# A change to a kernel

A Trainium2 kernel in raw Bass. Each change is traced through the code before it is run; then its result is given, and at the end why.

## The inputs

From the reference program:

~~~python
kernel_name = 'mk_xattn_seq_d2_seqx_r4_7a4cc7'
~~~

The reference program's inputs, by name, type and shape:

~~~text
x: float32 [2, 1024, 256]
ctx_768: float32 [2, 77, 192]
L0_xattn_wq1: float32 [256, 1024]
L0_xattn_wk1: float32 [256, 1024]
L0_xattn_wv1: float32 [256, 1024]
L0_xattn_wo1: float32 [1024, 256]
L0_xattn_bo1: float32 [256]
L0_xattn_wq2: float32 [256, 1024]
L0_xattn_wk2: float32 [192, 1024]
L0_xattn_wv2: float32 [192, 1024]
L0_xattn_wo2: float32 [1024, 256]
L0_xattn_bo2: float32 [256]
L0_xattn_w_ff1: float32 [256, 2048]
L0_xattn_b_ff1: float32 [2048]
L0_xattn_w_ff2: float32 [1024, 256]
L0_xattn_b_ff2: float32 [256]
L0_xattn_g1: float32 [256]
L0_xattn_b1: float32 [256]
L0_xattn_g2: float32 [256]
L0_xattn_b2: float32 [256]
L0_xattn_g3: float32 [256]
L0_xattn_b3: float32 [256]
L1_xattn_ln1_g: float32 [256]
L1_xattn_ln1_b: float32 [256]
L1_xattn_ln2_g: float32 [256]
L1_xattn_ln2_b: float32 [256]
L1_xattn_ln3_g: float32 [256]
L1_xattn_ln3_b: float32 [256]
L1_xattn_sa_wq: float32 [256, 1024]
L1_xattn_sa_wk: float32 [256, 1024]
L1_xattn_sa_wv: float32 [256, 1024]
L1_xattn_sa_wo: float32 [1024, 256]
L1_xattn_sa_bo: float32 [256]
L1_xattn_ca_wq: float32 [256, 1024]
L1_xattn_ca_wk: float32 [192, 1024]
L1_xattn_ca_wv: float32 [192, 1024]
L1_xattn_ca_wo: float32 [1024, 256]
L1_xattn_ca_bo: float32 [256]
L1_xattn_ff_w1: float32 [256, 2048]
L1_xattn_ff_b1: float32 [2048]
L1_xattn_ff_w2: float32 [1024, 256]
L1_xattn_ff_b2: float32 [256]
~~~

## The kernel

This version passes the check below. Parts that the changes do not touch are left out, as marked.

~~~python
import collections
from contextlib import ExitStack
import numpy as np
import concourse.bass as bass
from concourse import mybir
from concourse.alu_op_type import AluOpType as ALU
F32 = mybir.dt.float32
F16 = mybir.dt.float16
ACT = mybir.ActivationFunctionType
AX = mybir.AxisListType
P = 128
BATCH, TOKENS, DIM = 2, 1024, 256
# ... lines 13 to 19 left out
PAIRS = HEADS // 2
TILES = TOKENS // P
KC = DIM // P
BLK = 512
BLKS = TOKENS // BLK
# ... lines 25 to 30 left out
HALF = TILES // 2
KEY_STEPS = TILES // 2
# ... lines 33 to 35 left out
GROUPS = TILES // 2
# ... lines 37 to 41 left out
X_STEPS = X_TILES
X_ALL = BLKS * X_STEPS
X_RING, X_LAG = 4, 2
X_PARTS = [(i, h) for i in range(X_TILES) for h in range(X_HEADS)
           if h * CTX < i * X_STRIDE + X_ROWS and (h + 1) * CTX > i * X_STRIDE + (1 if i else 0)]
PEAK_GROUPS = [(0, 6), (6, 5), (11, 5)]
PEAKS_ROUND = 2 * (HALF * len(PEAK_GROUPS) + 1)
# ... lines 49 to 52 left out
def x_parts(j):
    half, i = divmod(j, X_TILES)
    out = []
    for n, (tile, h) in enumerate(X_PARTS):
        if tile == i:
            tiles = [t for t, other in X_PARTS if other == h]
            out.append((half * len(X_PARTS) + n, half * X_HEADS + h, tile == tiles[0], tile == tiles[-1]))
# ... lines 60 to 85 left out
X_LATER = [(HALF + t, g) for t in range(HALF) for g in range(len(PEAK_GROUPS))]
Step = collections.namedtuple("Step", "kind step par head ahead")
PEAK = ("max",)
HIGH = ("q", "k", "v", "merge", "ck", "cm", "cv")
def take(step):
    return Step("take", (step.kind, step.step), step.par, step.head, step.ahead)
# ... lines 92 to 97 left out
SCORE_RING, PEAK_RING, HIGH_RING = 2, 2, 1
MOVES = 12
def queries(par, ahead):
    return [Step("q", b, par, 0, ahead) for b in range(BLKS)]
def key_blocks(par, ahead):
    return [Step("k", b, par, 0, ahead) for b in range(BLKS)]
def values(par, ahead):
    return [Step("v", b, par, 0, ahead) for b in range(2)]
def maxima(par, head):
    first = [Step("arrive", 0, par, 0, 0)] if head == 0 else []
    tiles = [[Step("max", (t, h), par, head, 0) for h in range(BLKS)] for t in range(TILES)]
    tiles[0] = first + tiles[0]
    for half in range(2):
# ... lines 111 to 120 stand in the diff
    return [Step("polish" if s in polished(unit) else "refine", s, par, head, 0)]
def value(s, par, head):
    out = [Step("value", s, par, head, 0)]
    if s % KEY_STEPS == KEY_STEPS - 1:
        out.append(Step("gather", s // KEY_STEPS, par, head, 0))
    return out
def self_unit(pair, head):
    par, last, first = pair % 2, pair == PAIRS - 1, pair == 0
    nxt, behind = (((par, 1), (1 - par, 0)), ((1 - par, 0), (1 - par, 1)))[head]
    prv = (par, 0) if head == 1 else (1 - par, 1)
    before = head == 1 or not first
    after = (1 - head) if last else 2
    peaks_of = maxima(*nxt)[1:] if after else [[]] * (TILES - 1)
    peaks_of.append(maxima(*behind)[0] if after > 1 else [])
    second = SHIFT_STEPS[1]
    if first and head == 0:
        peaks_of, second = first_peaks(), HALF - 1
    placed = collections.defaultdict(list)
    if not last and head == 0:
        placed[0] = [Step("start", 0, 1 - par, 0, 1)]
        for at, step in zip((0, 1, 2, 4), queries(1 - par, 1) + key_blocks(1 - par, 1)):
            placed[at].append(step)
    elif not last:
        for at, step in zip((1, 3), values(1 - par, 1)):
            placed[at].append(step)
    if head == 1 and not first:
        for at, h in ((4, 0), (6, 1)):
            placed[at].append(Step("merge", h, 1 - par, 0, -1))
    if head == 0:
        placed[5].append(Step("ck", 0, par, 0, 0))
        placed[7].append(Step("cm", 0, par, 0, 0))
    else:
        placed[5].append(Step("cv", 0, par, 0, 0))
    loads = collections.defaultdict(list)
    if head == 0:
        if pair + 2 <= PAIRS:
            loads[1].append(Step("fetch", ("S", pair + 2), par, 0, 0))
        if pair < 6:
            loads[1].append(Step("split", ("W", pair), par, 0, 0))
        elif pair == 6:
            loads[3].append(Step("bias", 0, par, 0, 0))
        if pair == 1:
            loads[0].append(Step("reload", 0, par, 0, 0))
        loads[6].append(Step("fetch", ("C", pair + 1), par, 0, 0))
    else:
        if pair + 2 <= PAIRS:
            loads[3].append(Step("split", ("S", pair + 2), par, 0, 0))
        loads[7].append(Step("split", ("C", pair + 1), par, 0, 0))
        if pair < 5:
            loads[7].append(Step("fetch", ("W", pair + 1), par, 0, 0))
    out = [Step("unit", 0, par, head, 0)]
    for s in range(TILES):
        peaks = [step for step in peaks_of[s] if step.kind == "max"]
        if s == SHIFT_STEPS[0] and after:
            out.append(Step("shift", 0, *nxt, 0))
        elif s == second:
            out.append(Step("shift", 1, par, head, 0))
# ... lines 178 to 181 left out
        out.append(Step("score", s, par, head, 0))
# ... lines 183 to 189 left out
        if s >= LAG:
            out += value(s - LAG, par, head)
        elif before:
            out += value(TILES - LAG + s, *prv)
        if spread[2]:
            out += spread[2] + ends
    return out
def mark(name):
    return Step("mark", name, 0, 0, 0)
def self_steps():
    q, k, v = queries(0, 0), key_blocks(0, 0), values(0, 0)
    out = [Step("start", 0, 0, 0, 0)]
# ... lines 202 to 211 stand in the diff
    out += low(TILES - 1, par, 1, HEADS - 1) + taken([Step("merge", 0, par, 0, 0)]) + [mark("merge0")]
    for s in range(TILES - LAG, TILES):
        out += value(s, par, 1) + [mark(f"value{s}")]
    return out + taken([Step("merge", 1, par, 0, 0)])
STEPS = self_steps()
ALL = collections.Counter(s.kind for s in STEPS)
HIGHS = sum(ALL[k] for k in HIGH)
class Pace:
    def __init__(self, phase_round):
# ... lines 221 to 223 left out
    def walk(self, do, until=None):
        while self.next < len(STEPS):
            s = STEPS[self.next]
            self.next += 1
            if s.kind == "mark":
# ... lines 229 to 244 left out
    def tiles(self, step):
        return self.n("unit", times=TILES) + (step.step + 1 - self.back(step) * TILES)
    def shifts(self, step):
        return self.round * ALL["shift"] + 2 * self.here("unit") - (1 if step.step < KEY_STEPS else 0)
# ... lines 249 to 259 left out
def build(nc, io):
    ctx = ExitStack()
    with ctx:
# ... lines 263 to 355 left out
        first_loaded = [sem(f"first_loaded{p}") for p in range(GROUPS)]
# ... lines 357 to 375 left out
        norm_ready = sem("norm_ready")
        turned_full = sem("turned_full")
        turned_out = sem("turned_out")
        norm_split = sem("norm_split")
# ... lines 380 to 382 left out
        a = collections.namedtuple("Sems", names)(*[sem(f"self_{n}") for n in names.split()])
        xpeak_full = sem("xpeak_full")
        xpeak_free = sem("xpeak_free")
        xscores_full = sem("xscores_full")
# ... lines 387 to 409 left out
        def hold(eng, sem_, value):
            eng.wait_ge(sem_, value)
            eng.sem_inc(held, 1)
        @block.sync
        def _(sp):
# ... lines 415 to 437 left out
            def attention(g):
# ... lines 439 to 456 left out
                def do(step, pair):
# ... lines 458 to 471 left out
                    elif step.kind == "shift":
                        sp.wait_ge(a.shift_combined, pace.n("shift") + 1)
# ... lines 474 to 500 left out
            for g in range(ROUNDS):
# ... lines 502 to 504 left out
                for s, (block_, pair) in enumerate(X_MERGES[:X_LAID]):
                    sp.wait_ge(xlay_low, g * X_LAID + s + 1)
                    for part in range(2):
                        sp.dma_start_transpose(oT[part][:, pair, block_ * BLK:(block_ + 1) * BLK]
                                               .rearrange("p (t q) -> p t q", q=P),
                                               lay(s, part)).then_inc(xlaid[s % X_BUFFERS], 16)
# ... lines 511 to 521 left out
            for p in range(GROUPS):
                sp.wait_ge(y_free, (ROUNDS * 3 - 1) * TILES + 2 * (p + 1) + 2)
                tiles = slice(2 * p, 2 * (p + 1))
                sp.dma_start(io["out"][(ROUNDS - 1) % BATCH, 2 * p * P:2 * (p + 1) * P, :]
                             .rearrange("(t p) d -> p t d", p=P), x[:, tiles, :]).then_inc(x_stored, 16)
            sp.wait_ge(x_stored, (ROUNDS - 1 + GROUPS) * 16 + CREDIT)
        @block.gpsimd
        def _(pool):
# ... lines 530 to 571 left out
            def context_low():
                hold(pool, ctx_high, 2 * BATCH)
                for b in range(BATCH):
                    high, low = [t[:, :, :].rearrange("p c n -> p (c n)") for t in cT[b]]
                    last = pool.tensor_tensor(low, c32[:, 2 * b * CTX_COLS:2 * (b + 1) * CTX_COLS], high, ALU.subtract)
                last.then_inc(ctx_split, 1)
            splits = [1]
            def split(source, high, low, done):
                i = splits[0]
                splits[0] += 1
                e = i % 2
                hold(pool, raw_loaded[e], (i // 2 + 1) * 16)
                pool.tensor_scalar(high, source(e), W_SCALE, 1.0, ALU.mult, ALU.mult)
                pool.tensor_scalar(source(e), source(e), W_SCALE, 1.0, ALU.mult, ALU.mult)\
                    .then_inc(raw_scaled[e], 1)
                pool.wait_ge(raw_scaled[e], i // 2 + (1 if e else 0))
                pool.tensor_tensor(low, source(e), high, ALU.subtract).then_inc(raw_used[e], 1)
                pool.drain().then_inc(done, 1)
            def split_pair(kind):
                high, low = [wp[kind][:, part, :, :].rearrange("p s n -> p (s n)") for part in range(2)]
                split(lambda e: raw[e][:, 0:6 * P], high, low, self_split if kind == "S" else cross_split)
            def split_piece(n):
                at = n % 8
                high, low = [w[:, at * PIECE:(at + 1) * PIECE] for w in wide]
                split(lambda e: raw[e][:, :], high, low, piece_split)
            def norm(index, p):
                two = slice(2 * p, 2 * p + 2)
                pool.wait_ge(moments_ready, index * TILES + 2 * (p + 1))
                pool.tensor_tensor(var_eps[:, two], mean_var[:, two, 1], eps[:, :], ALU.add)\
                    .then_inc(var_ready, 1)
                pool.wait_ge(var_ready, index * GROUPS + (p + 1))
                pool.tensor_tensor(rstd[:, two], var_eps[:, two], minus_half[:, :], ALU.pow)\
                    .then_inc(rstd_ready, 1)
            def add_bias(index, row):
                if row:
                    pool.wait_ge(norm_ready, index * TILES + TILES)
                else:
                    hold(pool, rows_loaded, (index // (3 * BATCH) + 1) * 16)
                    pool.wait_ge(x_loaded, (index // 3 + 1) * 16)
                pool.tensor_tensor(x[:, :, :], x[:, :, :],
                                   rows[:, row, :].unsqueeze(1).to_broadcast([P, TILES, DIM]), ALU.add)\
                    .then_inc(bias_added, 1)
            def attention(g):
                pace = Pace(g)
                def do(step, pair):
                    if step.kind == "split":
                        kind, n = step.step
                        if kind == "W":
                            if g and n == 0:
                                hold(pool, y_full, g * (3 * TILES) - TILES)
                            elif g and n == 2:
                                hold(pool, up_full, g * (BLKS * FF_CHUNKS))
                            split_piece(n)
                        elif n < PAIRS or g + 1 < ROUNDS:
                            hold(pool, a.work_full, pace.n(*HIGH))
                            split_pair(kind)
                    elif step.kind == "bias":
                        add_bias(g * 3, 0)
                    elif step.kind == "polish":
                        slot = pace.slot(step)
                        pool.wait_ge(a.exp_done, pace.tiles(step) + SCORE_RING)
# ... lines 633 to 635 left out
            def cross(g):
                def polish(n):
                    slot = n % X_RING
                    pool.wait_ge(xexp_done, g * X_ALL + n + 1)
# ... lines 640 to 645 left out
                for n in range(X_ALL + X_LAG):
# ... lines 647 to 649 left out
                    if n < X_ALL and x_by_pool(n):
                        polish(n)
                    if n == 1:
                        add_bias(g * 3 + 1, 1)
                    elif n == 3:
                        hold(pool, y_full, g * (3 * TILES) + TILES)
                        split_piece(8)
                    elif n == 6:
                        split_piece(9)
            pool.sem_inc(bias_added, CREDIT)
            second_rows()
            for p in range(GROUPS):
                norm(0, p)
            constants()
            mask_rows()
            context_low()
            split_pair("C")
            for g in range(ROUNDS):
                attention(g)
                for p in range(GROUPS):
                    norm(g * 3 + 1, p)
# ... lines 671 to 683 stand in the diff
            pe.sem_inc(a.probs_used, RING)
            def three(out, left, right, first, last):
                pe.matmul(out, left[0], right[0], start=first, stop=False)
                pe.matmul(out, left[0], right[1], start=False, stop=False)
                return pe.matmul(out, left[1], right[0], start=False, stop=last)
            def attention(g):
                pace = Pace(g)
                b = g % BATCH
                def bank():
                    n = pace.here(*HIGH)
                    if n >= len(first_high):
                        pe.wait_ge(a.work_free, pace.n(*HIGH) + HIGH_RING)
                    elif n >= 4:
                        pe.wait_ge(a.work_free, pace.n(*HIGH) - 3 + HIGH_RING)
# ... lines 698 to 703 left out
                def weight(kind, c, column):
                    return [wp[kind][:, part, column + (c if column == 0 else 2 * c), :] for part in range(2)]
                def do(step, pair):
# ... lines 707 to 709 left out
                    elif step.kind in ("q", "k"):
                        if pace.here("start") == 1:
                            pe.wait_ge(norm_split, g * 3 * GROUPS + 2 * (s + 1))
                        out = bank()
                        for c in range(KC):
                            last = three(out[:, :], weight("S", c, 0 if step.kind == "q" else 2),
                                         [hT[part][:, c, s * BLK:(s + 1) * BLK] for part in range(2)],
                                         c == 0, c == KC - 1)
                        last.then_inc(a.work_full, 1)
                    elif step.kind == "v":
                        out = bank()
                        for i in range(4):
                            t = 4 * s + i
                            for c in range(KC):
                                last = three(out[:, i * P:(i + 1) * P],
                                             [hT[part][:, c, t * P:(t + 1) * P] for part in range(2)],
                                             weight("S", c, 3), c == 0, c == KC - 1)
                        last.then_inc(a.work_full, 1)
                    elif step.kind == "ck":
                        pe.wait_ge(cross_split, pace.n("ck") + 1)
                        out = bank()
                        for c in range(2):
                            last = three(out[:, 0:CTX], weight("C", c, 2),
                                         [cT[b][part][:, c, 0:CTX] for part in range(2)], c == 0, c == 1)
                        last.then_inc(a.work_full, 1)
                    elif step.kind == "cm":
                        out = bank()
                        for c in range(KC):
                            last = three(out[:, c * 2 * CTX:(c + 1) * 2 * CTX], weight("C", c, 0),
                                         [kd[part][:, :] for part in range(2)], True, True)
                        last.then_inc(a.work_full, 1)
                    elif step.kind == "cv":
                        out = bank()
                        for k, i in enumerate(sorted({i for i, h in X_PARTS if h // 2 == pair % HALF})):
                            cols = slice(x_offset(i), x_offset(i) + X_ROWS)
                            for c in range(2):
                                last = three(out[0:X_ROWS, k * P:(k + 1) * P],
                                             [cT[b][part][:, c, cols] for part in range(2)],
# ... lines 748 to 751 left out
                    elif step.kind == "max":
# ... lines 753 to 756 left out
                        first_query = t // HALF * BLK + t % HALF
                        pe.matmul(out[:, :], qa[par][head][:, first_query:first_query + (P - 1) * HALF + 1:HALF],
                                  ka[par][head][:, h * BLK:(h + 1) * BLK], start=True, stop=True)\
                            .then_inc(a.peak_full, 1)
                    elif step.kind == "score":
                        if pace.here("score") == 0:
                            pe.wait_ge(a.work_free, g * HIGHS + len(first_high) + HIGH_RING)
# ... lines 764 to 780 left out
                    elif step.kind == "value":
                        slot = pace.here("value") % RING
                        pe.wait_ge(a.polished if pace.polished(step) else a.refined, pace.lows(step))
                        first = s % KEY_STEPS == 0
                        if first:
                            pe.wait_ge(a.outs_free, pace.n("gather") + 1)
                        for i, k in enumerate([2 * (s % KEY_STEPS) + i for i in range(2)]):
                            v = vals[par][:, k, head, :]
                            for t in range(HALF):
# ... lines 790 to 807 left out
            def project(index, t, w, turned=None, last_merge=None, beside=None):
                out = y_bank(index, t)
                pe.wait_ge(y_free, index * TILES + (t + 1))
                for c in range(PAIRS):
                    if turned is not None and c >= PAIRS - X_TURNED:
                        pe.wait_ge(xmerge_free, turned + c - (PAIRS - X_TURNED) + 1)
                    if last_merge is not None and c == PAIRS - 1:
                        pe.wait_ge(a.work_free, last_merge)
# ... lines 816 to 822 left out
            def turn(index, p):
                pe.wait_ge(norm_ready, index * TILES + 2 * (p + 1))
                if index or p >= 2:
                    pe.wait_ge(turned_out, index * GROUPS + (p - 1))
                for c in range(KC):
                    for i in range(2):
                        last = pe.transpose(turn_bank(index, p)[:, (2 * c + i) * P:(2 * c + i + 1) * P],
                                            xn[:, (2 * p + i) % 4, c * P:(c + 1) * P], ident[:, :])
                last.then_inc(turned_full, 1)
            def cross(g, walk):
# ... lines 833 to 847 left out
                def peak(t, group):
                    h0, n = PEAK_GROUPS[group]
                    if group == 0 and t % 2 == 0:
                        pe.wait_ge(turned_out, (index + 1) * GROUPS + t // 2 + 1)
# ... lines 852 to 856 left out
                def shift(block_):
# ... lines 858 to 866 left out
                def score(n, beside):
# ... lines 868 to 871 left out
                    if n >= 2:
                        pe.wait_ge(xexp_done, g * X_ALL + n - 1)
                    if d == 0:
                        pe.wait_ge(norm_split, (index + 1) * GROUPS + 2 * (block_ + 1))
# ... lines 876 to 892 left out
                    last.then_inc(xscores_full, 1)
                def value(n):
# ... lines 895 to 898 left out
                    if n == 0:
                        pe.wait_ge(turned_out, (index + 2) * GROUPS)
                    for i in range(2):
                        for part, head, starts, ends in x_parts(2 * d + i):
# ... lines 903 to 906 left out
                            v = xv[0:X_ROWS, part, :]
                            for t in range(HALF):
# ... lines 909 to 921 left out
                def merge(block_, pair):
# ... lines 923 to 925 left out
                    for t in range(HALF):
# ... lines 927 to 929 left out
                first, second = (g + 1) * HIGHS - 1 + HIGH_RING, (g + 1) * HIGHS + HIGH_RING
# ... lines 931 to 934 left out
                project(index, 0, 0, last_merge=first)
# ... lines 936 to 941 left out
                turn(index + 1, 0)
                project(index, 4, 0, last_merge=second)
                turn(index + 1, 1)
# ... lines 945 to 950 left out
                turn(index + 1, 2)
                for t in range(2, HALF):
# ... lines 953 to 955 left out
                for n in range(X_ALL):
                    beside = {}
                    if n == 0:
                        beside[1] = shift, (0,)
                    elif n == X_LATER_STEPS + 1:
                        beside[0] = shift, (1,)
                    if n == 1:
                        turn(index + 1, 3)
                    for k in X_LATER_AT.get(n, ()):
                        beside[k] = peak, next(later)
                    score(n, beside)
                    if n >= X_LAG:
                        value(n - X_LAG)
                value(X_ALL - 2)
                pe.wait_ge(piece_split, g * PIECES + 8)
                pe.wait_ge(xexp_done, g * X_ALL + X_ALL - 1)
                for buffer in range(X_BUFFERS):
                    hold(pe, xlaid[buffer], x_laid(g, buffer, PAIRS))
                project(index + 1, 0, 0)
                value(X_ALL - 1)
# ... lines 976 to 981 left out
                for buffer in range(X_BUFFERS):
                    hold(pe, xlaid[buffer], x_laid(g, buffer))
                project(index + 1, 4, 0, turned=g * X_TURNED)
                turn(index + 2, 0)
                project(index + 1, 5, 0)
                turn(index + 2, 1)
                project(index + 1, 6, 0)
                project(index + 1, 7, 0)
            def feed_forward(g, ahead):
# ... lines 991 to 993 left out
                for n in range(BLKS * FF_CHUNKS):
                    s, m = divmod(n, FF_CHUNKS)
                    if m == 0:
                        pe.wait_ge(norm_split, index * GROUPS + 2 * (s + 1))
                    if n == 1:
                        pe.wait_ge(y_free, index * TILES + 2)
                    pe.wait_ge(inner_ready, base + (n + 1))
                    for half in (1, 0):
                        out = four[2 * ((n + 1) % 2) + half]
                        for c in range(KC):
                            at = (2 + 2 * c + half) * PIECE + m * P
                            last = three(out, [wide[part][:, at:at + P] for part in range(2)],
                                         [hT[part][:, c, s * BLK:(s + 1) * BLK] for part in range(2)],
                                         c == 0, c == KC - 1)
# ... lines 1008 to 1015 stand in the diff
                        ahead("k0")
                        turn(index + 1, 2)
# ... lines 1018 to 1033 stand in the diff
                            ahead(name)
            pe.wait_ge(consts_ready, 4)
            for p in range(GROUPS):
                turn(0, p)
            walk = attention(0)
            walk("shift")
            pe.wait_ge(consts_ready, 10 + 2 * len(X_PARTS))
            pe.wait_ge(ones_ready, 2)
            hold(pe, ctx_split, 1)
            for g in range(ROUNDS):
# ... lines 1044 to 1047 left out
        def _(act):
            act.sem_inc(a.exp_done, SCORE_RING)
            def attention(g):
# ... lines 1051 to 1054 left out
                def do(step, pair):
# ... lines 1056 to 1087 left out
                    elif step.kind == "cv":
                        out = bank()
                        mine = [(n, i, h) for n, (i, h) in enumerate(X_PARTS) if h // 2 == pair % HALF]
                        for n, i, h in mine:
                            at = (i - mine[0][1]) * P + h % 2 * DH
                            last = act.activation(xv[0:X_ROWS, pair // HALF * len(X_PARTS) + n, DH:2 * DH],
# ... lines 1094 to 1105 left out
            def norm(index, p, chunks=range(KC)):
                k, l = index % 3, index // (3 * BATCH)
                if 0 in chunks:
                    act.wait_ge(turned_full, index * GROUPS + (p + 1))
                    if index or p >= 2:
                        act.wait_ge(norm_split, index * GROUPS + (p - 1))
                for c in chunks:
                    source = turn_bank(index, p)[:, 2 * c * P:2 * (c + 1) * P]
                    gain = params[:, l, 2 * k * KC + c:2 * k * KC + c + 1]
                    bias = params[:, l, (2 * k + 1) * KC + c:(2 * k + 1) * KC + c + 1]
                    act.activation(hT[0][:, c, 2 * p * P:2 * (p + 1) * P], source, ACT.Identity,
                                   bias=bias, scale=gain)
                    last = act.activation(t32[:, p % 2, c, :], source, ACT.Identity,
                                          bias=bias, scale=gain)
                if KC - 1 in chunks:
                    last.then_inc(turned_out, 1)
            def cross(g):
                done = [g * X_TURNED]
                def merge(block_, pair):
                    s = block_ * PAIRS + pair
                    if s < X_LAID:
                        act.wait_ge(xouts_free, g * BLKS * HEADS + 2 * (s + 1))
                        if x_laid(g, s % X_BUFFERS, s):
                            hold(act, xlaid[s % X_BUFFERS], x_laid(g, s % X_BUFFERS, s))
# ... lines 1130 to 1135 left out
                def exponential(n):
                    act.wait_ge(xscores_full, g * X_ALL + n + 1)
# ... lines 1138 to 1147 left out
                for n in range(X_ALL + X_LAG + 1):
                    for m in x_merges(n):
                        merge(*m)
                    if n < X_ALL:
                        exponential(n)
            def feed_forward(g, ahead):
# ... lines 1154 to 1160 left out
                for n in range(BLKS * FF_CHUNKS):
# ... lines 1162 to 1164 left out
                    act.activation(gelu32[:, n % 2, :], four[2 * ((n + 1) % 2) + 1], ACT.Gelu, scale=W_BACK,
                                   bias=params[:, l, 6 * KC + FF_CHUNKS + m:6 * KC + FF_CHUNKS + m + 1])\
                       .then_inc(gelu_ready, 1)
                    if n < 2:
                        norm(index, n + 2)
                    if n:
                        high(n - 1)
                    if ahead and 8 <= n < 12:
                        norm(index + 1, (n - 8) // 2, [n % 2])
                    elif ahead and n == 13:
# ... lines 1175 to 1184 stand in the diff
            act.activation(wp["S"][:, 0, :, :].rearrange("p s n -> p (s n)"), raw[0][:, 0:6 * P],
                           ACT.Copy, scale=W_SCALE).then_inc(first_weights, 1)
            act.wait_ge(params_loaded, 16)
            for p in range(GROUPS):
                norm(0, p)
            walk = attention(0)
            walk("k0")
            hold(act, ctx_loaded, 16)
            for b in range(BATCH):
                for part in range(2):
                    cols = slice((2 * b + part) * CTX_COLS, (2 * b + part + 1) * CTX_COLS)
                    act.activation(cT[b][0][:, part, :], c32[:, cols], ACT.Copy).then_inc(ctx_high, 1)
            walk("q1 k1")
            act.wait_ge(a.work_free, 4 + HIGH_RING)
            for dest, source in moves("k", 0, 0):
                act.dma_start(dest, source).then_inc(a.head0_ready, 16)
            walk("v1")
            act.wait_ge(consts_ready, 10 + 2 * len(X_PARTS))
            hold(act, ctx_split, 1)
            for g in range(ROUNDS):
                walk()
                for p in range(GROUPS):
                    norm(g * 3 + 1, p)
                cross(g)
                for p in range(2):
                    norm(g * 3 + 2, p)
                walk = attention(g + 1) if g + 1 < ROUNDS else None
                feed_forward(g, walk)
        @block.vector
        def _(dve):
# ... lines 1215 to 1223 left out
            dve.sem_inc(a.work_free, HIGH_RING)
            dve.sem_inc(a.outs_free, 1)
            def attention(g):
# ... lines 1227 to 1230 left out
                def do(step, pair):
# ... lines 1232 to 1239 left out
                    if kind in ("q", "k"):
                        parts = staged["qk".index(kind)]
                        cols = slice(s * BLK, (s + 1) * BLK)
                        dve.scalar_tensor_tensor(out=parts[1][:, cols], in0=out[:, :],
                                                 scalar=Q_BACK if kind == "q" else W_BACK,
                                                 in1=parts[0][:, cols], op0=ALU.mult, op1=ALU.subtract)\
                           .then_inc(a.work_free, 1)
                    elif kind == "v":
                        v = vals[par][:, :, :, :].rearrange("p t h w -> p (t h) w")[:, 8 * s:8 * (s + 1), :]
                        dve.scalar_tensor_tensor(out=v[:, :, 0:DH],
                                                 in0=out[:, :].rearrange("p (n d) -> p n d", d=DH),
                                                 scalar=W_BACK, in1=v[:, :, DH:2 * DH],
                                                 op0=ALU.mult, op1=ALU.subtract).then_inc(a.work_free, 1)
                    elif kind == "merge":
                        upper, lower = [oT[i][:, pair, s * BLK:(s + 1) * BLK] for i in range(2)]
                        dve.tensor_tensor(lower, out[:, :], upper, ALU.subtract).then_inc(a.work_free, 1)
                    elif kind == "ck":
                        for h in range(2):
                            mine, cols = slice(h * DH, (h + 1) * DH), slice(h * CTX, (h + 1) * CTX)
                            last = dve.scalar_tensor_tensor(out=kd[1][mine, cols], in0=out[mine, 0:CTX],
                                                            scalar=W_BACK, in1=kd[0][mine, cols],
                                                            op0=ALU.mult, op1=ALU.subtract)
                        last.then_inc(a.work_free, 1)
                    elif kind == "cm":
                        upper, lower = [m[:, :, pair * 2 * CTX:(pair + 1) * 2 * CTX] for m in m_all]
                        dve.scalar_tensor_tensor(out=lower,
                                                 in0=out[:, 0:4 * CTX].rearrange("p (c n) -> p c n", c=KC),
                                                 scalar=W_BACK, in1=upper, op0=ALU.mult, op1=ALU.subtract)\
                           .then_inc(a.work_free, 1)
                    elif kind == "cv":
                        mine = [(n, i, h) for n, (i, h) in enumerate(X_PARTS) if h // 2 == pair % HALF]
                        for n, i, h in mine:
                            at = (i - mine[0][1]) * P + h % 2 * DH
                            v = xv[0:X_ROWS, pair // HALF * len(X_PARTS) + n, :]
                            last = dve.scalar_tensor_tensor(out=v[:, 0:DH], in0=out[0:X_ROWS, at:at + DH],
                                                            scalar=mask[0:X_ROWS, n:n + 1], in1=v[:, DH:2 * DH],
                                                            op0=ALU.mult, op1=ALU.subtract)
                        last.then_inc(a.work_free, 1)
# ... lines 1278 to 1284 left out
                    elif step.kind == "combine":
                        dve.wait_ge(a.peak_free, pace.n(*PEAK) + PEAK_RING)
                        dve.wait_ge(a.row_ready, pace.n("combine", times=16) + CREDIT)
                        dve.tensor_reduce(shift16[s][:, :], minima[:, s * HALF:(s + 1) * HALF, :],
                                          AX.X, ALU.min)\
                           .then_inc(a.shift_combined, 1)
                    elif step.kind == "refine":
                        slot = pace.slot(step)
                        dve.wait_ge(a.exp_done, pace.tiles(step) + SCORE_RING)
                        dve.tensor_tensor(prob[1][:, slot, :], prob32[:, slot, :],
                                          prob[0][:, slot, :], ALU.subtract).then_inc(a.refined, 1)
                    elif step.kind == "gather":
                        dve.wait_ge(a.probs_used, pace.n("value") + RING)
                        view = self_outs[:, 0:HALF * OUT_W].rearrange("p (t w) -> p t w", w=OUT_W)
                        inverse = inv[:, s * HALF:(s + 1) * HALF]
                        dve.reciprocal(inverse, view[:, :, DH]).then_inc(a.inverse_ready, 1)
                        dve.wait_ge(a.inverse_ready, pace.n("gather") + 1)
                        dve.tensor_tensor(o_nat[:, par, s * HALF:(s + 1) * HALF, head * DH:(head + 1) * DH],
                                          view[:, :, 0:DH], inverse.unsqueeze(2).to_broadcast([P, HALF, DH]),
# ... lines 1304 to 1312 left out
            def normalise(index, p):
                source = x if index % 3 else x_next
                dve.wait_ge(rstd_ready, index * GROUPS + (p + 1))
                if index or p >= 2:
                    dve.wait_ge(turned_full, index * GROUPS + (p - 1))
                for t in (2 * p, 2 * p + 1):
                    dve.tensor_scalar(xn[:, t % 4, :], source[:, t, :], mean_var[:, t, 0:1], rstd[:, t:t + 1],
                                      ALU.subtract, ALU.mult).then_inc(norm_ready, 1)
            def split(index, p):
                dve.wait_ge(turned_out, index * GROUPS + (p + 1))
                cols = slice(2 * p * P, 2 * (p + 1) * P)
                dve.tensor_tensor(hT[1][:, :, cols], t32[:, p % 2, :, :], hT[0][:, :, cols], ALU.subtract)\
                   .then_inc(norm_split, 1)
# ... lines 1326 to 1332 left out
            def cross(g, walk):
# ... lines 1334 to 1343 left out
                def shift(block_):
# ... lines 1345 to 1352 left out
                def refine(n):
                    slot = n % X_RING
                    dve.wait_ge(xexp_done, g * X_ALL + n + 1)
                    dve.tensor_tensor(prob[1][0:X_ROWS, slot, :], prob32[0:X_ROWS, slot, :],
                                      prob[0][0:X_ROWS, slot, :], ALU.subtract).then_inc(xrefined, 1)
                def gather(n):
                    block_, d = divmod(n, X_STEPS)
                    for h in x_ended(d):
                        seq = block_ * HEADS + h
                        dve.wait_ge(xheads_full, g * BLKS * HEADS + seq + 1)
                        view = x_outs[seq % len(x_outs)][:, 0:HALF * OUT_W].rearrange("p (t w) -> p t w", w=OUT_W)
                        inverse = inv[:, h % 2 * HALF:(h % 2 + 1) * HALF]
# ... lines 1365 to 1369 left out
                        at = (s // 2 % 2) * HALF
                        dve.tensor_tensor(o_nat[:, s % 2, at:at + HALF, h % 2 * DH:(h % 2 + 1) * DH],
                                          view[:, :, 0:DH], inverse.unsqueeze(2).to_broadcast([P, HALF, DH]),
# ... lines 1373 to 1391 left out
                split(index + 1, 0)
                take_y(index, 5)
                moments_of(index + 1, 2)
                split(index + 1, 1)
# ... lines 1396 to 1402 left out
                for t in range(2, HALF):
# ... lines 1404 to 1406 left out
                shift(0)
                split(index + 1, 2)
                later = iter(X_LATER)
                for n in range(X_ALL):
                    for at in X_LATER_AT.get(n, ()):
                        if n == 2 and at == 0:
                            split(index + 1, 3)
                        peak(*next(later))
                    if n == X_LATER_STEPS + 1:
                        shift(1)
# ... lines 1417 to 1420 left out
                refine(X_ALL - 1)
                gather(X_ALL - 2)
                dve.wait_ge(bias_added, index + (2 + CREDIT))
                take_y(index + 1, 0)
                gather(X_ALL - 1)
# ... lines 1426 to 1433 left out
                for buffer in range(2):
                    hold(dve, xlaid[buffer], x_laid(g, buffer))
# ... lines 1436 to 1438 left out
                split(index + 2, 0)
                take_y(index + 1, 5)
                moments_of(index + 2, 2)
                split(index + 2, 1)
# ... lines 1443 to 1447 left out
            def feed_forward(g, ahead):
# ... lines 1449 to 1458 left out
                                             in1=oT[0][:, m, cols], op0=ALU.mult, op1=ALU.subtract)\
                       .then_inc(inner_low, 1)
                for n in range(BLKS * FF_CHUNKS):
                    m = n % FF_CHUNKS
                    dve.wait_ge(gelu_ready, base + (n + 1))
                    if n >= 2:
                        dve.wait_ge(inner_low, base + (n - 1))
                    dve.scalar_tensor_tensor(out=inner32[:, n % 2, :], in0=four[2 * ((n + 1) % 2)],
                                             scalar=bias_a[:, m:m + 1], in1=gelu32[:, n % 2, :],
# ... lines 1468 to 1473 stand in the diff
                        if n == 2:
                            hold(dve, next_loaded, (g + 1) * 16)
                        moments(index + 1, n - 2)
# ... lines 1477 to 1496 stand in the diff
                            ahead(name)
            for p in range(2):
                hold(dve, first_loaded[p], 16)
                moments(0, p)
            normalise(0, 0)
            normalise(0, 1)
            for p in range(2, GROUPS):
                hold(dve, first_loaded[p], 16)
                moments(0, p)
            dve.wait_ge(first_weights, 1)
            high, low = [wp["S"][:, part, :, :].rearrange("p s n -> p (s n)") for part in range(2)]
# ... lines 1508 to 1511 left out
            split(0, 0)
            normalise(0, 3)
            for p in range(1, GROUPS):
                split(0, p)
            hold(dve, params_loaded, 16)
            walk = attention(0)
            walk("shift")
# ... lines 1519 to 1568 left out
~~~

## The check

Each version is built for the chip and then run in the instruction-level simulator with its race detector on. The run must end, and the outputs must be finite and agree with the reference within bounds. A version can fail by a data race, a semaphore race, a deadlock, NaN or inf, wrong values, a read of memory that it has not written, or a refusal by the build. The simulator fills memory that was never written with NaN and refuses most reads of bytes that still belong to an earlier tile. The race detector takes semaphore waits and drains, with what follows from them, as order. Queue order serves between TensorE's matmuls and transposes, except in the row-tile case below; on another engine it does not order a compute instruction's write after an earlier compute instruction's read, whatever the distance. It also counts as data races, when nothing orders them, two engines on one PSUM bank and 32-partition quadrant, reads included; two matmuls from different row tiles of one tiling mode into one bank and quadrant; and two Pool instructions in which different Q7 cores both read or both write the same 16 partitions, the cores being counted from each operand's start partition. A wait on an engine's compute instruction covers its earlier compute instructions. Most reads of SBUF or PSUM bytes last written under another tensor's name are refused, padding included.

## Change 1, to the kernel above

~~~diff
--- before.py
+++ after.py
@@ -111,10 +111,13 @@
         last = (half + 1) * HALF - 1
         tiles[last] = tiles[last] + [Step("combine", half, par, head, 0)]
     return tiles
+AHEAD_TILES = 6
+MAXIMA_OF = {4: range(0, 2), 5: range(2, 4), 6: range(4, 5), 7: range(5, 6)}
+MAXIMA_BY = {4: "max1", 5: "max3", 6: "max4", 7: "max5"}
 def first_peaks():
     own, other = maxima(0, 0), maxima(0, 1)
-    return [own[4] + own[5], own[6] + own[7], other[0] + other[1], other[2] + other[3], other[4], other[5],
-            other[6] + other[7], maxima(1, 0)[0]]
+    return [own[6] + own[7], other[0], other[1] + other[2], other[3], other[4], other[5] + other[6],
+            other[7], maxima(1, 0)[0]]
 def polished(unit):
     return POLISHED[unit % 2] if unit else FIRST_POLISHED
 def low(s, par, head, unit):
@@ -202,10 +205,11 @@
     for name, part in (("q0", q[:1]), ("k0", k[:1]), ("q1 k1", q[1:] + k[1:]), ("v0", v[:1])):
         out += taken(part) + [mark(name)]
     out += taken(v[1:]) + [Step("split", ("S", 1), 0, 0, 0), mark("v1")]
-    for n, tile in enumerate(maxima(0, 0)[:HALF]):
+    for n, tile in enumerate(maxima(0, 0)[:AHEAD_TILES]):
         at = 1 + max(i for i, step in enumerate(tile) if step.kind == "max" and step.step[1] == 0)
         out += tile[:at] + [mark(f"max{n} first")] + tile[at:] + [mark(f"max{n}")]
-    out += [Step("shift", 0, 0, 0, 0), mark("shift")]
+        if n == HALF - 1:
+            out += [Step("shift", 0, 0, 0, 0), mark("shift")]
     for pair in range(PAIRS):
         out += self_unit(pair, 0) + self_unit(pair, 1)
     par = (PAIRS - 1) % 2
@@ -671,13 +675,15 @@
                 cross(g)
                 for p in range(GROUPS):
                     norm(g * 3 + 2, p)
-                add_bias(g * 3 + 2, 2)
+                hold(pool, xscores_full, (g + 1) * X_ALL)
+                hold(pool, norm_split, (g * 3 + 3) * GROUPS)
+                split_piece(6)
                 if g + 1 < ROUNDS:
                     for p in range(GROUPS):
                         norm(g * 3 + 3, p)
-                hold(pool, xscores_full, (g + 1) * X_ALL)
-                split_piece(6)
+                    hold(pool, norm_ready, (g * 3 + 3) * TILES + HALF)
                 split_piece(7)
+                add_bias(g * 3 + 2, 2)
         @block.tensor
         def _(pe):
             pe.sem_inc(a.scores_full, CREDIT)
@@ -1008,8 +1014,8 @@
                     last.then_inc(up_full, 1)
                     if n < 2:
                         turn(index, n + 2)
-                    elif ahead and n in (8, 9):
-                        turn(index + 1, n - 8)
+                    elif ahead and n in (8, 10):
+                        turn(index + 1, n // 2 - 4)
                     elif ahead and n == 13:
                         ahead("q0")
                     elif ahead and n == 14:
@@ -1018,16 +1024,18 @@
                     elif ahead and n == 15:
                         turn(index + 1, 3)
                 pe.wait_ge(piece_split, (g + 1) * PIECES)
-                marks = {1: ["q1 k1"], 2: ["v0"], 3: ["v1"], 6: ["shift"]}
+                marks = {1: ["q1 k1"], 2: ["v0"], 3: ["v1"], 5: ["shift"]}
                 for t in range(TILES):
                     if t == 0:
                         pe.wait_ge(inner_ready, base + BLKS * FF_CHUNKS + 1)
                     if t % HALF == 0:
                         pe.wait_ge(inner_low, base + (t // HALF + 1) * FF_CHUNKS)
                     beside = {}
-                    if ahead and t in (4, 5):
-                        names = [f"max{2 * (t - 4) + i}{end}" for i in range(2) for end in (" first", "")]
-                        beside = {c: (lambda name=name: ahead(name)) for c, name in zip((0, 2, 4, 6), names)}
+                    if ahead and t >= HALF:
+                        tiles = range(MAXIMA_OF[t].start, MAXIMA_OF[t].stop)
+                        names = [f"max{i}{end}" for i in tiles for end in (" first", "")]
+                        places = (0, 2, 4, 6) if len(tiles) == 2 else (2, 5)
+                        beside = {c: (lambda name=name: ahead(name)) for c, name in zip(places, names)}
                     project(index, t, 6, beside=beside)
                     if ahead:
                         for name in marks.get(t, []):
@@ -1175,10 +1183,10 @@
                         ahead("q0")
                     elif ahead and n == 14:
                         ahead("k0")
+                        norm(index + 1, 2)
+                if ahead:
+                    norm(index + 1, 3)
                 high(BLKS * FF_CHUNKS - 1)
-                if ahead:
-                    norm(index + 1, 2)
-                    norm(index + 1, 3)
             act.wait_ge(consts_ready, 3)
             act.activation(inv[:, 0:2], eps[:, :], ACT.Exp)
             hold(act, raw_loaded[0], 16)
@@ -1468,6 +1476,8 @@
                                              op0=ALU.add, op1=ALU.mult).then_inc(inner_ready, 1)
                     if n < 2:
                         split(index, n + 2)
+                    elif ahead and n in (11, 12):
+                        split(index + 1, n - 11)
                     if n:
                         low(n - 1)
                     if ahead and 2 <= n < 6:
@@ -1477,20 +1487,20 @@
                     elif ahead and n in (6, 7):
                         normalise(index + 1, n - 6)
                     elif ahead and n in (11, 12):
-                        split(index + 1, n - 11)
                         normalise(index + 1, n - 9)
                     elif ahead and n == 14:
                         ahead("q0")
                     elif ahead and n == 15:
                         ahead("k0")
+                        split(index + 1, 2)
                 low(BLKS * FF_CHUNKS - 1)
                 dve.wait_ge(bias_added, index + (1 + CREDIT))
-                marks = {1: ["q1 k1"], 2: ["v0"], 3: ["v1"], 6: ["shift"]}
+                marks = {1: ["q1 k1"], 2: ["v0"], 3: ["v1"], 5: ["shift"]}
                 for t in range(TILES):
-                    if ahead and t < 2:
-                        split(index + 1, t + 2)
-                    if ahead and t in (4, 5):
-                        ahead(f"max{2 * (t - 4) + 1}")
+                    if ahead and t == 0:
+                        split(index + 1, 3)
+                    if ahead and t >= HALF:
+                        ahead(MAXIMA_BY[t])
                     take_y(index, t)
                     if ahead:
                         for name in marks.get(t, []):
~~~

### Trace

1. Hunks in order.
- `first_peaks` and `AHEAD_TILES`/`MAXIMA_OF`/`MAXIMA_BY`: which key-maximum tiles run early and which run in the first unit.
- `self_steps`: six tiles ahead instead of four, with the `shift` step and mark after tile 3.
- Pool: `add_bias(g*3+2, 2)` goes last, `split_piece(6)` goes ahead of the next norms, and there are new holds on `norm_split` and `norm_ready`.
- PE: `turn(index+1, 1)` moves from n=9 to n=10, and peaks run beside `project` at t=4..7.
- PE and DVE: the `shift` mark moves from t=6 to t=5.
- ACT: `norm(index+1, 2)` moves into n==14, and `norm(index+1, 3)` goes ahead of the last `high`. Touched: `hT[0]`, `t32`, turn banks, `turned_out`.
- DVE: `split(index+1, 0/1)` goes ahead of `low`, split 2 goes to n==15, and split 3 stays at t==0. Touched: `hT[1]`, `norm_split`.

2. Step list. `own[6]+own[7]`, `other[0]`, `other[1]+other[2]`, `other[3]`, `other[4]`, `other[5]+other[6]`, `other[7]`, `maxima(1, 0)[0]` make eight entries for eight tiles. Tiles 0..5 of head 0 are ahead and 6, 7 fall in s=0, so each tile is issued once. `combine` for half 0 hangs on tile 3, and the shift step follows that tile. `combine` for half 1 hangs on tile 7 at s=0, ahead of `second = HALF - 1 = 3`. The list is consistent.

3. Mark walk. PE at t=4 walks "max0 first", "max0", "max1 first", "max1". At t=5 it walks max2 and max3, then "shift"; at t=6 max4, at t=7 max5. DVE walks max1, max3, max4, max5 at t=4..7, with "shift" after `take_y` at t=5. Both engines follow the same order. With two-tile groups PE runs at most a tile ahead before a `peak_free` wait, as with the earlier groups of two. The t=6 and t=7 `y_bank` placement against the peak banks is in omitted lines and is not guessed at.

4. Pool order: does DVE starve? Take index = 3g+2. DVE waits `bias_added, index + (1 + CREDIT)` only after its 16 trips. Pool before that needs `norm_split` (3g+3)*GROUPS, given by `split(index, n + 2)` at n=0, 1. It then needs `moments_ready` for index+1 from n=2..5, and `norm_ready` (3g+3)*TILES+4 from `normalise(index+1, 0/1)` at n=6, 7. Those precede the DVE wait, and `normalise` at n=6 needs only `rstd_ready`, which Pool gives before its `norm_ready` hold. PE's `piece_split, (g + 1) * PIECES` comes after its own loop, so no cycle shows. The SP lines that fetch pieces 6 and 7 are omitted.

5. Bias data. `add_bias(index, 2)` waits `norm_ready, index*TILES+TILES`, so every `normalise(3g+2)` read of `x` is over. `normalise(3g+3)` reads `x_next`, because its index is a multiple of 3. The addition stays before `take_y` through `bias_added`: three additions a round make 3g+3 = index+1. The reorder keeps its data.

6. Turns and splits of the first half. PE `turn(index+1, 1)` at n=10 needs `norm_ready` from DVE n=7 and `turned_out` (index+1)*4, given by ACT `norm(index, 3)` at n=1. ACT reads it at n=10, 11. DVE `split(index+1, 0)` at n=11 needs ACT n=9, and `split(index+1, 1)` at n=12 needs ACT n=11, whose program order precedes gelu 12. `normalise(index+1, 3)` at n=12 needs `turned_full` for p=1, from PE n=10. The moved `split` does not wait on the `low` now behind it.

7. First-half overwrite. Norms of index+1 for p=0, 1 write `hT[0]` columns 0:512. PE reads columns `s * BLK:(s + 1) * BLK`. With eight chunks a block (branches reach n==15, and `m == 0` starts a block), s=0 covers n=0..7 and s=1 covers n=8..15. `turn(index+1, 0)` at n=8 increments `turned_full` after all s=0 matmuls, and ACT waits on it. That overwrite is ordered.

8. Second-half overwrite: is `norm(index+1, 2)` at ACT n==14 ordered after the last reader of its columns? It writes `hT[0][:, c, 2 * p * P:2 * (p + 1) * P]` with p=2, columns 512:768. PE reads `hT[part][:, c, 512:1024]` on every trip from n=8 through n=15.

9. PE program order near the end: up-matmuls n=14, `up_full`, `ahead("k0")`, `turn(index + 1, 2)`, then up-matmuls n=15, `up_full`, `turn(index + 1, 3)`. The `turned_full` value for p=2, (index+1)*4+3, can thus arrive before up-matmuls n=15 are issued. A wait on it covers only PE's earlier instructions.

10. ACT side at n==14: gelu 14 after up 14, `high(13)`, `ahead("k0")`, then the norm. Its waits are `turned_full, index * GROUPS + (p + 1)` and `norm_split, index * GROUPS + (p - 1)`, both with the index+1 passed in. The second is (index+1)*4+1, from DVE split 0 at n=11. "k0" depends on PE's k0 matmuls, also before up 15. None of these stands for up 15.

11. Could the other direction order it, with up 15 waiting for the write? PE's n=15 wait is `inner_ready, base + 16`. Whether the credit makes that DVE trip 13 or 14, DVE trip 14 needs only gelu 14, which ACT issues before the norm. So the write does not precede the read either. In the old code the norm came after `high(BLKS * FF_CHUNKS - 1)` and gelu 15, hence after up 15. The move drops that order.

12. The effect: PE reads `hT[0]` columns 512:768 for chunk 7 while ACT replaces them with the next round's normalised input. `hT` is indexed by part, chunk and column only, so no second copy absorbs this. The engines are independent and synchronise only through semaphores, as the Trainium skill states in its architecture overview. The path runs whenever `g + 1 < ROUNDS` makes `ahead` non-None.

13. The remaining moves. ACT `norm(index+1, 3)` follows gelu 15, hence up 15, and waits for PE turn 3 at n=15, so columns 768:1024 are ordered. DVE `split(index+1, 2)` at n=15 follows gelu 15 too, so its write of `hT[1]` is ordered. `t32[:, 0]`, rewritten by norm 2, waits for `norm_split` from split 0, its reader. Only norm 2 is exposed.

14. Weighing: no wait cycle shows in the printed lines, and the step list and bias order hold. The unordered pair is `hT[0]` columns 512:768, read by PE up-matmuls n=15 and written by ACT `norm(index+1, 2)`. It exists on every schedule, and the race detector needs no unlucky timing to report it. Wrong values could follow from the same pair but come later. The forecast is a data race in the first round that has a successor.

Verdict before the run: it fails with a data race (chance of passing: 4 in 100).

### Result

The version failed with a data race.

~~~text
RaceCondition: Single-core race (core 0)
WRITE(hT0) without proper synchronization with prior op READ(hT0) which is PE instruction #6109, but this WRITE is only synchronized with PE instructions through #6100.
Prior Instruction I-10252 :  PE Matmult out=[dt.float32@scores0_set:[[1024, 128], [1, 512]]] in=[dt.float16@hT0_set+512:[[2048, 128], [1, 512]], dt.float16@wide1_set+2944:[[8608, 128], [1, 128]]] start_tensor_calc=False stop_tensor_calc=False tile_size=(128, 128) tile_position=(0, 0) 
Current Instruction I-32972 : ACT Activation wait:S[norm_split]>=13 out=[dt.float16@hT0_set+512:[[2048, 128], [1, 256]]] in=[dt.float32@work0_set:[[512, 128], [1, 256]], dt.float32@params_set+2:[[56, 128], [1, 1]], dt.float32@params_set:[[56, 128], [1, 1]], 0] func=ActivationFunctionType.Identity 
~~~

## Trying a fix

Steps 8 to 12 found this. `norm_split` >= 13 is `(index + 1) * 4 + 1` with index 2, hence `norm(3, 2)`. It overwrites `hT0+512`; PE #6109 is an up-matmul n=15 read, beyond #6100. The write must follow gelu 15.

~~~diff
--- before.py
+++ after.py
@@ -1184,6 +1184,6 @@
                     elif ahead and n == 14:
                         ahead("k0")
-                        norm(index + 1, 2)
                 if ahead:
+                    norm(index + 1, 2)
                     norm(index + 1, 3)
                 high(BLKS * FF_CHUNKS - 1)
~~~

After the loop, norm 2 follows gelu 15, which needs both n=15 up results, so its write follows those reads. DVE split 2 then waits for norm 2 before `low(15)`, but the norm needs only turn 2 and split 0, and `high(15)` needs a product DVE has already issued, so no cycle appears. Norm 3 keeps its place behind norm 2. The remaining risk is a race hidden by the first, likely in the left-out bank assignments at t=6 and t=7. Chance of passing: 77 in 100.

The patched version passed the check.

The run confirms that placing norm 2 behind gelu 15 closes the race; the patched version was not run on a chip. It cures the fault and gives up the overlap of norm 2 with up 15. "The write must follow gelu 15" is too strict: it must follow the n=15 reads, so an `up_full` wait for them at `n == 14` would also do. The gelu and `high(15)` arguments guess at left-out lines. No other place needs mending.

## Why change 1 failed

A write must be ordered by a wait after another engine's read; the check and its message give that rule. Before the change, the norm stood after the loop and `high(BLKS * FF_CHUNKS - 1)`. The place after the loop is what protected these columns: the patched version passed with the norm ahead of that `high`. The Trainium skill's architecture overview calls unsynchronised access to the same memory a real hazard, so a chip could get wrong values (not run).

The trace in hindsight. The forecast before the run was right. Steps 8 to 10 decided it.

Step 11 is false in "DVE trip 14 needs only gelu 14": it also waits `inner_low, base + (n - 1)`, that is base+13. This does not order the pair. Its "trip 13 or 14" was left open; the credit of `inner_ready` is not in the printed lines.

Step 1 is false in "split 3 stays at t==0": the old `split(index + 1, t + 2)` under `t < 2` ran split 3 at t==1, and the change moves it to t==0. Step 4 is false in "`normalise` at n=6 needs only `rstd_ready`": it also waits `turned_full, index * GROUPS + (p - 1)`, here (index+1)*4-1, which PE's `turn(index, 2)` at n=0 gives, so no cycle follows.

Step 3's `peak_free` claim and steps 10 and 13's gelu order rested on left-out lines. The patched version keeps the change's Pool order, peak places and earlier marks, so these passed in the simulator along with it, though no run tested them alone.

To carry over. When an overwrite of a shared buffer is moved earlier, find the last instruction that reads those columns and check that the write is ordered after it, by a wait on that read's own increment or on one ordered after the read; here the turn waited on was issued one trip before the last reads.
